# A change to a kernel

A Trainium2 kernel in Tile for eight cores. Each change is traced through the code before it is run; then its result is given, and at the end why.

## The inputs

From the reference program:

~~~python
kernel_name = 'mk_macaron_d1_jaxref_r8_8e3625'
~~~

The reference program's inputs, by name, type and shape, before any split over the cores:

~~~text
L0_attn_hidden_states: bfloat16 [8, 256, 128]
L0_attn_Wq: bfloat16 [128, 128]
L0_attn_Wk: bfloat16 [128, 128]
L0_attn_Wv: bfloat16 [128, 128]
L0_attn_Wg: bfloat16 [128, 128]
L0_attn_Wo: bfloat16 [128, 128]
L0_attn_lepe_w: bfloat16 [128, 1, 5]
L0_attn_lepe_b: bfloat16 [128]
L0_ffn_Wr: bfloat16 [128, 8]
L0_ffn_br: bfloat16 [8]
L0_ffn_W1: bfloat16 [8, 128, 512]
L0_ffn_b1: bfloat16 [8, 512]
L0_ffn_W2: bfloat16 [8, 512, 128]
L0_ffn_b2: bfloat16 [8, 128]
~~~

## The kernel

This version passes the check below.

~~~python
import numpy as np
import concourse.bass as bass
import concourse.tile as tile
from concourse import mybir
BF = mybir.dt.bfloat16
F32 = mybir.dt.float32
U32 = mybir.dt.uint32
ALU = mybir.AluOpType
ACTF = mybir.ActivationFunctionType
AX = mybir.AxisListType
ET = mybir.EngineType
P = 128
S = 256
E = 8
EPS = 1e-5
def input_shard_spec():
    return {"L0_attn_hidden_states": (("core_a", "core_b", "hbm"), None, None)}
def _tables():
    import ml_dtypes
    ident = np.eye(P, dtype=np.float32)
    rt = np.zeros((P, P), np.float32)
    for h in range(8):
        for j in range(8):
            rt[h * 16 + 8 + j, h * 16 + j] = -1.0
            rt[h * 16 + j, h * 16 + 8 + j] = 1.0
    inv = 1.0 / 10000.0 ** (np.arange(0, 16, 2, dtype=np.float32) / 16)
    fr = np.arange(S, dtype=np.float32)[:, None] * inv[None, :]
    emb = np.concatenate([fr, fr], axis=-1)
    cos, sin = np.cos(emb), np.sin(emb)
    cosT = np.tile(cos.T, (8, 1)) * 0.25
    sinT = np.tile(sin.T, (8, 1)) * 0.25
    tk = np.stack([cos, sin], axis=1).reshape(2, P, 32).transpose(1, 0, 2)
    tf = np.stack([cos[:, :8], sin[:, :8]], axis=1).reshape(2, P, 16).transpose(1, 0, 2)
    head = np.arange(P) // 16
    mask = (head[:, None] == head[None, :]).astype(np.float32)
    mask8 = (head[:, None] == np.arange(8)[None, :]).astype(np.float32)
    sel8 = ((np.arange(P) % 8)[:, None] == (np.arange(16) % 8)[None, :]).astype(np.float32)
    iota8 = np.tile(np.arange(8, dtype=np.float32), (P, 1))
    sub = ident.copy()
    sub[P - 1, :] = -1.0
    sub[P - 1, P - 1] = 0.0
    cb = np.concatenate([sub, ident, rt, tk.reshape(P, 64), mask], axis=1)
    cf = np.concatenate([iota8, ident, tf.reshape(P, 32), mask8, sel8, cosT, sinT], axis=1)
    return np.ascontiguousarray(cb.astype(ml_dtypes.bfloat16)), np.ascontiguousarray(cf.astype(np.float32))
def kernel(tc: tile.TileContext, ins: dict, outs: list) -> None:
    nc = tc.nc
    x_d = ins["L0_attn_hidden_states"]
    out = outs[0]
    cb_np, cf_np = _tables()
    cb_d = nc.inline_tensor(cb_np, name="cb")
    cf_d = nc.inline_tensor(cf_np, name="cf")
    with (
        tc.sbuf_pool(name="w", bufs=1) as wp,
        tc.sbuf_pool(name="a", bufs=1) as ap,
        tc.sbuf_pool(name="h", bufs=8) as hp,
        tc.psum_pool(name="ph", bufs=4) as php,
        tc.psum_pool(name="py", bufs=2) as pyp,
        tc.psum_pool(name="pm", bufs=1) as pmp,
        tc.psum_pool(name="pj", bufs=1) as pjp,
        tc.manual_schedule(engines={ET.PE, ET.DVE, ET.Activation, ET.SP, ET.Pool}),
    ):
        x = ap.tile([P, 2, P], BF, name="x")
        nc.sync.dma_start(out=x[:], in_=x_d[:, :, :].rearrange("o (t p) d -> p (o t) d", t=2))
        zt = wp.tile([P, 512], BF, name="zt")
        nc.vector.memset(zt[:], 0.0)
        b2 = wp.tile([P, P], BF, name="b2")
        nc.vector.memset(b2[:], 0.0)
        cb = wp.tile([P, cb_np.shape[1]], BF, name="cb")
        cf = wp.tile([P, cf_np.shape[1]], F32, name="cf")
        sub = cb[:, 0:128]
        ident = cb[:, 128:256]
        irt = cb[:, 128:384]
        tok_t = cb[:, 384:448]
        mask = cb[:, 448:576]
        iota8 = cf[:, 0:8]
        ident32 = cf[:, 8:136]
        tokf = cf[:, 136:168]
        mask8 = cf[:, 168:176]
        sel16 = cf[:, 176:192]
        trigT = cf[:, 192:704].rearrange("p (a s) -> p a s", a=2)
        W1r = wp.tile([P, E, 512], BF, name="W1r")
        W1b = wp.tile([P, E, 512], BF, name="W1b")
        W1 = wp.tile([P, E, 512], BF, name="W1")
        W2 = wp.tile([P, E, 4, P], BF, name="W2")
        w1_d = ins["L0_ffn_W1"]
        w2_d = ins["L0_ffn_W2"]
        wr_d = ins["L0_ffn_Wr"]
        Wrr = wp.tile([P, E], BF, name="Wrr")
        Wrb = wp.tile([P, E], BF, name="Wrb")
        Wrh = wp.tile([P, E], BF, name="Wrh")
        Wrl = wp.tile([P, E], BF, name="Wrl")
        Wraw = wp.tile([P, 5, P], BF, name="Wraw")
        lw = wp.tile([P, 5], BF, name="lw")
        lb = wp.tile([P, 1], BF, name="lb")
        nc.vector.memset(Wrb[:], 0.0)
        nc.scalar.dma_start(out=cb[:, 0:256], in_=cb_d[:, 0:256])
        nc.gpsimd.dma_start(out=Wrr[0 : P - 1, :], in_=wr_d[0 : P - 1, :])
        nc.gpsimd.dma_start(out=Wrr[P - 1 : P, :], in_=ins["L0_ffn_br"][:].rearrange("(o e) -> o e", o=1))
        nc.gpsimd.dma_start(out=Wrb[0 : P - 1, :], in_=wr_d[P - 1 : P, :].to_broadcast([P - 1, E]))
        nc.gpsimd.dma_start(
            out=W1[P - 1 : P, :, :], in_=ins["L0_ffn_b1"][:, :].rearrange("(o e) h -> o e h", o=1)
        )
        nc.gpsimd.dma_start(out=b2[0:E, :], in_=ins["L0_ffn_b2"][:, :])
        nc.gpsimd.dma_start(out=lw[:], in_=ins["L0_attn_lepe_w"][:, :, :].rearrange("c o k -> c (o k)"))
        nc.gpsimd.dma_start(out=lb[:], in_=ins["L0_attn_lepe_b"][:].rearrange("(c o) -> c o", o=1))
        def ld1(e):
            nc.sync.dma_start(out=W1r[:, e, :], in_=w1_d[e, :, :])
            if e != 3:
                nc.sync.dma_start(out=W1b[:, e, :], in_=w1_d[e, P - 1 : P, :].to_broadcast([P, 512]))
        def ld2(e):
            nc.sync.dma_start(out=W2[:, e, :, :], in_=w2_d[e, :, :].rearrange("(p c) d -> p c d", c=4))
        ld1(0)
        ld1(1)
        ld2(0)
        nc.sync.dma_start(out=cf[:, 0:8], in_=cf_d[:, 0:8])
        ld1(2)
        ld1(3)
        ld2(1)
        ld1(4)
        ld1(5)
        ld2(2)
        ld1(6)
        ld2(3)
        ld1(7)
        for e in range(4, E):
            ld2(e)
        for i, n in enumerate(("Wq", "Wk", "Wv", "Wg", "Wo")):
            nc.sync.dma_start(out=Wraw[:, i, :], in_=ins["L0_attn_" + n][:, :])
        nc.sync.dma_start(out=cb[:, 256:], in_=cb_d[:, 256:])
        nc.sync.dma_start(out=cf[:, 8:192], in_=cf_d[:, 8:192])
        nc.sync.dma_start(out=cf[:, 192:], in_=cf_d[:, 192:])
        ones = wp.tile([P, P], BF, name="ones")
        nc.vector.memset(ones[:], 1.0)
        ctok = wp.tile([P, 8], BF, name="ctok")
        nc.vector.memset(ctok[:], float(S) / P)
        epst = wp.tile([P, 1], F32, name="epst")
        nc.vector.memset(epst[:], EPS)
        xn1 = ap.tile([P, 2, P], BF, name="xn1")
        xn3 = ap.tile([P, 2, P], BF, name="xn3")
        nc.vector.memset(xn1[:, :, P - 1 :], 1.0)
        nc.vector.memset(xn3[:, :, P - 1 :], 1.0)
        aT = ap.tile([P, S + 4], BF, name="aT")
        nc.vector.memset(aT[:, 0:2], 0.0)
        nc.vector.memset(aT[:, 2 + S :], 0.0)
        junk = pjp.tile([P, 512], F32, name="junk")
        def warm(n, w=512):
            for _ in range(n):
                nc.tensor.matmul(junk[:, 0:w], lhsT=zt[:, 0:P], rhs=zt[:, 0:w], start=True, stop=True)
        def sub_w1(e):
            eng = nc.gpsimd if e in (5, 6) else nc.vector
            eng.tensor_tensor(
                out=W1[0 : P - 1, e, :], in0=W1r[0 : P - 1, e, :], in1=W1b[0 : P - 1, e, :], op=ALU.subtract
            )
        class LN:
            def __init__(self, nm, src, dst, width):
                self.src, self.dst, self.w = src, dst, width
                self.st = ap.tile([P, 2, 6], F32, name=nm + "st")
                self.mv = ap.tile([P, 2, 2], F32, name=nm + "mv")
                self.sd = ap.tile([P, 2], F32, name=nm + "sd")
                self.rs = ap.tile([P, 2], F32, name=nm + "rs")
            def stats(self, t):
                nc.vector.bn_stats(self.st[:, t, :], self.src[t])
            def aggr(self, t):
                nc.vector.bn_aggr(self.mv[:, t, :], self.st[:, t, :])
            def sqrt(self, t0, t1):
                nc.scalar.activation(self.sd[:, t0:t1], self.mv[:, t0:t1, 1], ACTF.Sqrt, bias=epst[:])
            def recip(self, t0, t1):
                nc.vector.reciprocal(self.rs[:, t0:t1], self.sd[:, t0:t1])
            def norm(self, t):
                nc.vector.tensor_scalar(
                    self.dst[:, t, 0 : self.w], self.src[t][:, 0 : self.w],
                    self.mv[:, t, 0:1], self.rs[:, t : t + 1], op0=ALU.subtract, op1=ALU.mult,
                )
        class Router:
            def __init__(self, nm, xT):
                self.xT = xT
                mk = lambda s, n, d=F32: ap.tile(s, d, name=nm + n)
                self.mx = mk([P, 2, E], "mx")
                self.ix = mk([P, 2, E], "ix", U32)
                self.th = mk([P, 2, E], "th")
                self.om = mk([P, 2, E + 1], "om")
                nc.vector.memset(self.om[:, :, E:], -2.0 * E)
                self.eq = mk([P, 2, E], "eq")
                self.sm = mk([P, 2], "sm")
                self.ixf = mk([P, 2], "ixf")
                self.gate = mk([P, 2, E], "gate")
                self.gb = mk([P, 2, P], "gb", BF)
                self.gT = mk([P, 2, P], "gT", BF)
                nc.vector.memset(self.gb[:], 0.0)
            def logits(self, ts):
                self.pl = (pmp if ts[0] == 0 else pjp).tile([P, 2, E], F32, name="pm" if ts[0] == 0 else "junk")
                for t in ts:
                    sl = self.xT[:, t * P : (t + 1) * P]
                    nc.tensor.matmul(self.pl[:, t, :], lhsT=sl, rhs=Wrh[:], start=True, stop=False)
                    nc.tensor.matmul(self.pl[:, t, :], lhsT=sl, rhs=Wrl[:], start=False, stop=True)
            def steps(self, ts, joint):
                r = slice(ts[0], ts[-1] + 1)
                n = len(ts)
                om, th, pl, sm, eq = self.om, self.th, self.pl, self.sm, self.eq
                bc = lambda v: v.rearrange("p (t o) -> p t o", o=1).to_broadcast([P, n, E])
                def top():
                    for t in ts:
                        nc.vector.max(self.mx[:, t, :], pl[:, t, :])
                    if joint:
                        for t in ts:
                            nc.vector.max_index(self.ix[:, t, :], self.mx[:, t, :], pl[:, t, :])
                        nc.vector.tensor_tensor(out=th[:, r, :], in0=pl[:, r, :], in1=bc(self.mx[:, r, 0]), op=ALU.subtract)
                def index():
                    if not joint:
                        for t in ts:
                            nc.vector.max_index(self.ix[:, t, :], self.mx[:, t, :], pl[:, t, :])
                def tanh():
                    if joint:
                        nc.scalar.activation(th[:, r, :], th[:, r, :], ACTF.Tanh, scale=-1.0)
                    else:
                        for t in ts:
                            nc.scalar.activation(
                                th[:, t, :], pl[:, t, :], ACTF.Tanh, bias=self.mx[:, t, 0:1], scale=-1.0
                            )
                def ixf():
                    nc.vector.tensor_copy(self.ixf[:, r], self.ix[:, r, 0])
                def equal():
                    nc.vector.tensor_tensor(
                        out=eq[:, r, :], in0=iota8.rearrange("p (o e) -> p o e", o=1).to_broadcast([P, n, E]),
                        in1=bc(self.ixf[:, r]), op=ALU.is_equal,
                    )
                def gates():
                    for dst in (self.gate[:, r, :], self.gb[:, r, 0:E]):
                        nc.vector.tensor_tensor(out=dst, in0=eq[:, r, :], in1=bc(sm[:, r]), op=ALU.mult)
                return [
                    top,
                    tanh,
                    index,
                    ixf,
                    equal,
                    lambda: nc.vector.tensor_scalar(om[:, r, 0:E], th[:, r, :], 0.25, 0.25, op0=ALU.mult, op1=ALU.add),
                    lambda: nc.vector.reciprocal(om[:, r, 0:E], om[:, r, 0:E]),
                    lambda: nc.vector.tensor_reduce(sm[:, r], om[:, r, :], axis=AX.X, op=ALU.add),
                    lambda: nc.vector.reciprocal(sm[:, r], sm[:, r]),
                    gates,
                ]
            def gT_pe(self, ts, pool=pmp, name="pm"):
                self.pg = pool.tile([P, 2, P], BF, name=name)
                for t in ts:
                    nc.tensor.transpose(self.pg[:, t, :], self.gb[:, t, :], ident)
            def gT_ev(self, ts, copy=nc.vector.tensor_copy):
                a, b = ts[0], ts[-1] + 1
                copy(self.gT[:, a:b, :], self.pg[:, a:b, :])
            def b2_pe(self, ts, pool=pmp, name="pm"):
                self.pbb = pool.tile([P, 2, P], F32, name=name)
                for t in ts:
                    nc.tensor.matmul(self.pbb[:, t, :], lhsT=self.gT[:, t, :], rhs=b2[:], start=True, stop=True)
            def b2_add(self, acc, ts):
                a, b = ts[0], ts[-1] + 1
                nc.vector.tensor_tensor(out=acc[:, a:b, :], in0=self.pbb[:, a:b, :], in1=acc[:, a:b, :], op=ALU.add)
        xT1 = ap.tile([P, S], BF, name="xT1")
        xT3 = ap.tile([P, S], BF, name="xT3")
        r1 = Router("r1", xT1)
        r3 = Router("r3", xT3)
        x1 = ap.tile([P, 2, P], F32, name="x1")
        ln1 = LN("l1", [x[:, 0, :], x[:, 1, :]], xn1, P - 1)
        warm(8)
        ln1.stats(0)
        ln1.stats(1)
        ln1.aggr(0)
        ln1.sqrt(0, 1)
        ln1.aggr(1)
        ln1.sqrt(1, 2)
        ln1.recip(0, 1)
        ln1.recip(1, 2)
        ln1.norm(0)
        ln1.norm(1)
        sub_w1(0)
        pt = pmp.tile([P, 2, P], BF, name="pm")
        for t in range(2):
            nc.tensor.transpose(pt[:, t, :], xn1[:, t, :], ident)
        warm(1, 256)
        wr32 = wp.tile([P, E], F32, name="wr32")
        nc.vector.tensor_tensor(out=wr32[:], in0=Wrr[:], in1=Wrb[:], op=ALU.subtract)
        for t in range(2):
            nc.vector.tensor_copy(xT1[:, t * P : (t + 1) * P], pt[:, t, :])
        nc.vector.tensor_scalar(Wrh[:], wr32[:], 0.5, None, op0=ALU.mult)
        sub_w1(1)
        nc.vector.scalar_tensor_tensor(Wrl[:], wr32[:], 0.5, Wrh[:], op0=ALU.mult, op1=ALU.subtract)
        hs = {}
        def up1(e):
            h = hp.tile([P, 4, S], BF, name="h1")
            for hf in range(2):
                ph = php.tile([P, 2, S], F32, name="ph")
                for c in range(2):
                    nc.tensor.matmul(
                        ph[:, c, :], lhsT=W1[:, e, 2 * hf + c :: 4], rhs=xT1[:], start=True, stop=True
                    )
                nc.scalar.activation(h[:, 2 * hf : 2 * hf + 2, :], ph[:], ACTF.Gelu)
            hs[e] = h
        def down1(e):
            h = hs.pop(e)
            if e % 2:
                py = [pjp.tile([P, P], F32, name="junk"), pmp.tile([P, P], F32, name="pm")]
            else:
                py = [pyp.tile([P, P], F32, name="py") for t in range(2)]
            for t in range(2):
                for c in range(4):
                    nc.tensor.matmul(
                        py[t][:], lhsT=h[:, c, t * P : (t + 1) * P], rhs=W2[:, e, c, :],
                        start=(c == 0), stop=(c == 3),
                    )
            return py
        def comb1(e, py, ts=(0, 1)):
            for t in ts:
                nc.vector.scalar_tensor_tensor(
                    x1[:, t, :], py[t][:], r1.gate[:, t, e : e + 1], (x if e == 0 else x1)[:, t, :],
                    op0=ALU.mult, op1=ALU.add,
                )
        diag = wp.tile([P, 5, P], BF, name="diag")
        W4 = wp.tile([P, 4, P], BF, name="W4")
        Wqo = wp.tile([P, 4, P], BF, name="Wqo")
        Wl = wp.tile([P, 4, P], BF, name="Wl")
        Wk32 = wp.tile([P, 2, P], F32, name="Wk32")
        up1(0)
        r1.logits((0, 1))
        st = r1.steps((0, 1), True)
        st[0]()
        st[1]()
        sub_w1(2)
        up1(1)
        st[2]()
        st[3]()
        ps3 = php.tile([P, 512], F32, name="ph")
        nc.tensor.matmul(ps3[:], lhsT=sub, rhs=W1r[:, 3, :], start=True, stop=True)
        nc.vector.tensor_copy(W1[0 : P - 1, 3, :], ps3[0 : P - 1, :])
        py0 = down1(0)
        up1(2)
        st[5]()
        st[4]()
        st[6]()
        sub_w1(4)
        for f in st[7:]:
            f()
        up1(3)
        py1 = down1(1)
        sub_w1(5)
        sub_w1(6)
        for j in range(5):
            nc.gpsimd.tensor_tensor(
                out=diag[:, j, :], in0=ident, in1=lw[:, j : j + 1].to_broadcast([P, P]), op=ALU.mult
            )
        comb1(0, py0)
        comb1(1, py1)
        for e in range(2, E):
            if e + 2 < E:
                up1(e + 2)
            if e == 2:
                r1.gT_pe((0, 1), php, "ph")
                r1.gT_ev((0, 1))
            if e == 3:
                r1.b2_pe((0, 1), php, "ph")
                r1.b2_add(x1, (0, 1))
                sub_w1(7)
            py = down1(e)
            if e < E - 1:
                comb1(e, py)
        pwa = php.tile([P, 4, P], F32, name="ph")
        nc.tensor.matmul(pwa[:, 0:2, :], lhsT=Wraw[:, 1, :], rhs=irt, start=True, stop=True)
        nc.tensor.matmul(pwa[:, 2, :], lhsT=Wraw[:, 2, :], rhs=ident, start=True, stop=True)
        nc.tensor.matmul(pwa[:, 3, :], lhsT=Wraw[:, 3, :], rhs=ident, start=True, stop=True)
        pwb = php.tile([P, 4, P], F32, name="ph")
        nc.tensor.matmul(pwb[:, 0:2, :], lhsT=Wraw[:, 0, :], rhs=irt, start=True, stop=True)
        nc.tensor.matmul(pwb[:, 2, :], lhsT=Wraw[:, 4, :], rhs=ident, start=True, stop=True)
        nc.tensor.matmul(pwb[:, 3, :], lhsT=Wraw[:, 2, :], rhs=diag[:, 4, :], start=True, stop=True)
        pwc = php.tile([P, 4, P], F32, name="ph")
        nc.tensor.matmul(pwc[:], lhsT=Wraw[:, 2, :], rhs=diag[:, 0:4, :], start=True, stop=True)
        xa = ap.tile([P, 2, P], F32, name="xa")
        ln2 = LN("l2", [x1[:, 0, :], x1[:, 1, :]], xa, P)
        comb1(E - 1, py, (0,))
        comb1(E - 1, py, (1,))
        ln2.stats(0)
        ln2.stats(1)
        ln2.aggr(0)
        ln2.sqrt(0, 1)
        ln2.aggr(1)
        ln2.sqrt(1, 2)
        ln2.recip(0, 1)
        ln2.recip(1, 2)
        ln2.norm(0)
        ln2.norm(1)
        nc.scalar.copy(W4[:], pwa[:])
        nc.scalar.copy(Wqo[:], pwb[:])
        pwo = [pjp.tile([P, P], F32, name="junk")]
        def resid(t):
            nc.tensor.matmul(pwo[t][:], lhsT=ident32, rhs=x1[:, t, :], start=True, stop=False)
        resid(0)
        junk = php.tile([P, 512], F32, name="ph")
        warm(3, 512)
        warm(1, 256)
        pts = [pmp.tile([P, P], F32, name="pm"), pyp.tile([P, P], F32, name="py")]
        pCK = pyp.tile([P, 32], F32, name="py")
        pC = pCK[:, 0:16].rearrange("p (a j) -> p a j", a=2)
        for t in range(2):
            nc.tensor.transpose(pts[t][:], xa[:, t, :], ident32)
        for t in range(2):
            nc.tensor.matmul(
                pCK[:, 0:16], lhsT=xa[:, t, :], rhs=tokf[:, t * 16 : t * 16 + 16], start=(t == 0), stop=(t == 1)
            )
        aTf = aT[:, 2 : 2 + S]
        aL = ap.tile([P, S], BF, name="aL")
        Cs = ap.tile([P, 2, 2, 8], BF, name="Cs")
        km = ap.tile([P, 2, 2, P], BF, name="km")
        vv = ap.tile([P, 2, P], BF, name="vv")
        kvb = ap.tile([P, P], BF, name="kvb")
        qm32 = ap.tile([P, 2, 2, P], F32, name="qm32")
        qmb = ap.tile([P, 2, 2, P], BF, name="qmb")
        qml = ap.tile([P, 2, 2, P], BF, name="qml")
        ks = ap.tile([P, 1], F32, name="ks")
        kj = ap.tile([P, 16], F32, name="kj")
        ksh = ap.tile([P, 8], BF, name="ksh")
        ksl = ap.tile([P, 8], BF, name="ksl")
        gS = ap.tile([P, S], BF, name="gS")
        lgT = ap.tile([P, S], BF, name="lgT")
        rec = ap.tile([P, 2, 8], F32, name="rec")
        ot = ap.tile([P, 2, P], BF, name="ot")
        oT = ap.tile([P, 2, P], BF, name="oT")
        tok = [slice(t * P, (t + 1) * P) for t in range(2)]
        nc.vector.tensor_copy(Wl[:], pwc[:])
        for t in range(2):
            nc.scalar.copy(aTf[:, tok[t]], pts[t][:])
            nc.vector.tensor_tensor(out=aL[:, tok[t]], in0=pts[t][:], in1=aTf[:, tok[t]], op=ALU.subtract)
        nc.scalar.copy(Cs[:, :, 0, :], pC)
        nc.vector.tensor_tensor(out=Cs[:, :, 1, :], in0=pC, in1=Cs[:, :, 0, :], op=ALU.subtract)
        pk = []
        k32 = ap.tile([P, 2, P], F32, name="k32")
        def kproj(t):
            pkt = (php, pmp)[t].tile([P, 2, P], F32, name=("ph", "pm")[t])
            nc.tensor.matmul(pkt[:], lhsT=aTf[:, tok[t]], rhs=W4[:, 0:2, :], start=True, stop=True)
            pk.append(pkt)
        def kmul(t):
            if t:
                nc.scalar.copy(k32[:], pk[t][:])
            (nc.vector, nc.gpsimd)[t].tensor_tensor(
                out=km[:, t, :, :].rearrange("p a (h d) -> p a h d", h=8),
                in0=(pk[0], k32)[t][:].rearrange("p a (h d) -> p a h d", h=8),
                in1=tok_t[:, t * 32 : t * 32 + 32].rearrange("p (a o d) -> p a o d", a=2, o=1)
                .to_broadcast([P, 2, 8, 16]),
                op=ALU.mult,
            )
        pv = pyp.tile([P, 2, P], F32, name="py")
        pqs = []
        def qproj(t):
            pq = php.tile([P, 2, P], F32, name="ph")
            for a in range(2):
                nc.tensor.matmul(pq[:, a, :], lhsT=Wqo[:, a, :], rhs=aTf[:, tok[t]], start=True, stop=False)
                nc.tensor.matmul(pq[:, a, :], lhsT=Wqo[:, a, :], rhs=aL[:, tok[t]], start=False, stop=True)
            pqs.append(pq)
        def qmul(t):
            nc.vector.tensor_tensor(out=qm32[:, t, :, :], in0=pqs[t][:], in1=trigT[:, :, tok[t]], op=ALU.mult)
        kproj(0)
        kproj(1)
        kmul(0)
        kmul(1)
        qproj(0)
        for a in range(2):
            nc.tensor.matmul(pCK[:, 16:32], lhsT=W4[:, a, :], rhs=Cs[:, a, :, :], start=(a == 0), stop=(a == 1))
        for u in range(2):
            nc.tensor.matmul(pv[:, u, :], lhsT=aTf[:, tok[u]], rhs=W4[:, 2, :], start=True, stop=True)
        qproj(1)
        qmul(0)
        nc.vector.scalar_tensor_tensor(
            kj[:], pCK[:, 16:32], 1.0, sel16, op0=ALU.mult, op1=ALU.mult, accum_out=ks[:]
        )
        nc.scalar.copy(vv[:], pv[:])
        qmul(1)
        nc.vector.tensor_scalar(ksh[:], mask8, ks[:], None, op0=ALU.mult)
        for t in range(2):
            nc.scalar.copy(qmb[:, t, :, :], qm32[:, t, :, :])
        pg = php.tile([P, S], F32, name="ph")
        nc.tensor.matmul(pg[:], lhsT=W4[:, 3, :], rhs=aTf, start=True, stop=True)
        nc.scalar.copy(gS[:], pg[:])
        pl = php.tile([P, S], F32, name="ph")
        pn = [php.tile([P, P], F32, name="ph") for t in range(2)]
        pkv = pyp.tile([P, P], F32, name="py")
        def lepe(j):
            lhsT = Wl[:, j, :] if j < 4 else Wqo[:, 3, :]
            nc.tensor.matmul(pl[:], lhsT=lhsT, rhs=aT[:, j : j + S], start=(j == 0), stop=(j == 4))
        def vsum(t):
            for u in range(2):
                nc.tensor.matmul(pn[t][:], lhsT=ones[:], rhs=vv[:, u, :], start=(u == 0), stop=False)
        def kv(t):
            for a in range(2):
                nc.tensor.matmul(
                    pkv[:], lhsT=km[:, t, a, :], rhs=vv[:, t, :], start=(t + a == 0), stop=(t + a == 2)
                )
        lepe(0)
        lepe(1)
        kv(0)
        vsum(0)
        kv(1)
        lepe(2)
        lepe(3)
        lepe(4)
        nc.vector.tensor_tensor(out=qml[:, 0, :, :], in0=qm32[:, 0, :, :], in1=qmb[:, 0, :, :], op=ALU.subtract)
        nc.vector.scalar_tensor_tensor(ksl[:], mask8, ks[:], ksh[:], op0=ALU.mult, op1=ALU.subtract)
        nc.vector.tensor_tensor(out=kvb[:], in0=pkv[:], in1=mask, op=ALU.mult)
        nc.gpsimd.tensor_tensor(out=qml[:, 1, :, :], in0=qm32[:, 1, :, :], in1=qmb[:, 1, :, :], op=ALU.subtract)
        pd = [pyp.tile([P, 8], F32, name="py"), pmp.tile([P, 8], F32, name="pm")]
        def num(t):
            for a in range(2):
                nc.tensor.matmul(pn[t][:], lhsT=qmb[:, t, a, :], rhs=kvb[:], start=False, stop=(a == 1))
        def den(t):
            nc.tensor.matmul(pd[t][:], lhsT=ones[:], rhs=ctok[:], start=True, stop=False)
            for q, k in ((qmb, ksh), (qmb, ksl), (qml, ksh)):
                for a in range(2):
                    nc.tensor.matmul(
                        pd[t][:], lhsT=q[:, t, a, :], rhs=k[:], start=False, stop=(q is qml and a == 1)
                    )
        leb = ap.tile([P, S], BF, name="leb")
        nc.scalar.activation(leb[:], pl[:], ACTF.Identity, bias=lb[:])
        for t in range(2):
            nc.gpsimd.tensor_tensor(out=lgT[:, tok[t]], in0=leb[:, tok[t]], in1=gS[:, tok[t]], op=ALU.mult)
        x2 = ap.tile([P, 2, P], F32, name="x2")
        pwo.append(php.tile([P, P], F32, name="ph"))
        den(0)
        num(0)
        vsum(1)
        den(1)
        num(1)
        resid(1)
        po = [pyp.tile([P, P], BF, name="py"), pyp.tile([P, P], BF, name="py")]
        ln3 = LN("l3", [p[:] for p in pwo], xn3, P - 1)
        def recip(t):
            nc.vector.reciprocal(rec[:, t, :], pd[t][:])
        def over(t):
            nc.vector.tensor_tensor(
                out=ot[:, t, :].rearrange("p (h d) -> p h d", h=8),
                in0=pn[t][:].rearrange("p (h d) -> p h d", h=8),
                in1=rec[:, t, :].rearrange("p (h o) -> p h o", o=1).to_broadcast([P, 8, 16]),
                op=ALU.mult,
            )
            nc.tensor.transpose(po[t][:], ot[:, t, :], ident)
        def project(t):
            nc.vector.tensor_tensor(out=oT[:, t, :], in0=po[t][:], in1=gS[:, tok[t]], op=ALU.mult)
            nc.tensor.matmul(pwo[t][:], lhsT=oT[:, t, :], rhs=Wqo[:, 2, :], start=False, stop=True)
        def gated_lepe(t):
            nc.tensor.matmul(pwo[t][:], lhsT=lgT[:, tok[t]], rhs=Wqo[:, 2, :], start=False, stop=False)
        recip(0)
        over(0)
        recip(1)
        gated_lepe(0)
        over(1)
        project(0)
        gated_lepe(1)
        project(1)
        junk = php.tile([P, 512], F32, name="ph")
        warm(5)
        ln3.stats(0)
        ln3.aggr(0)
        ln3.sqrt(0, 1)
        ln3.stats(1)
        ln3.aggr(1)
        ln3.sqrt(1, 2)
        ln3.recip(0, 1)
        ln3.norm(0)
        ln3.recip(1, 2)
        x3 = ap.tile([P, 2, P], F32, name="x3")
        x3b = ap.tile([P, 2, P], F32, name="x3b")
        x3c = ap.tile([P, P], F32, name="x3c")
        pt0 = pmp.tile([P, P], BF, name="pm")
        nc.tensor.transpose(pt0[:], xn3[:, 0, :], ident)
        nc.vector.tensor_copy(x2[:, 0, :], pwo[0][:])
        nc.vector.tensor_copy(xT3[:, 0:P], pt0[:])
        ln3.norm(1)
        nc.vector.tensor_copy(x2[:, 1, :], pwo[1][:])
        hs2 = {}
        def up2(u):
            t, e = divmod(u, E)
            h = hp.tile([P, 4, P], BF, name="h2")
            ph = php.tile([P, 4, P], F32, name="ph")
            for c in range(4):
                nc.tensor.matmul(
                    ph[:, c, :], lhsT=W1[:, e, c::4], rhs=xT3[:, t * P : (t + 1) * P], start=True, stop=True
                )
            hs2[u] = h, ph
            if u != 1:
                up2_act(u)
        def up2_act(u):
            h, ph = hs2[u]
            nc.scalar.activation(h[:], ph[:], ACTF.Gelu)
        def down2(u):
            t, e = divmod(u, E)
            h, _ = hs2.pop(u)
            if u == 2 or (u >= 11 and u % 4 == 3):
                py = pmp.tile([P, P], F32, name="pm")
            elif u >= 5 and u % 4 == 1:
                py = pjp.tile([P, P], F32, name="junk")
            else:
                py = pyp.tile([P, P], F32, name="py")
            for c in range(4):
                nc.tensor.matmul(py[:], lhsT=h[:, c, :], rhs=W2[:, e, c, :], start=(c == 0), stop=(c == 3))
            return py
        mine = [ap.tile([P, P], BF, name=f"mine{t}") for t in range(2)]
        every0 = ap.tile([64, 8, 2 * P], BF, name="every0")
        every1 = [ap.tile([32, 8, 2 * P], BF, name=f"every1{h}") for h in range(2)]
        def comb2(u, py):
            t, e = divmod(u, E)
            g = r3.gate[:, t, e : e + 1]
            if e == 1:
                nc.vector.tensor_scalar(x3b[:, t, :], py[:], g, None, op0=ALU.mult)
                return
            acc = x3b if e % 2 == 1 else x3
            nc.vector.scalar_tensor_tensor(
                x3c[:] if u == 2 * E - 1 else acc[:, t, :], py[:], g, (x2 if e == 0 else acc)[:, t, :], op0=ALU.mult, op1=ALU.add
            )
        def join(t, out):
            nc.vector.tensor_tensor(out=out, in0=x3[:, t, :], in1=x3c[:] if t else x3b[:, t, :], op=ALU.add)
        def store(t, h, every, q):
            n = 2 * every.shape[0]
            lo = t * P + h * n
            q.dma_start(
                out=out[:, lo : lo + n, :].rearrange("r (p a) d -> p r (a d)", a=2), in_=every[:]
            )
        def bcast(cc, every, src, sem):
            return cc.remote_dma_broadcast_einops(
                every[:], src, remote_sem=sem, repeat="R (p a) f -> S p R (a f)", sizes={"a": 2}
            )
        def send(t):
            if t == 0:
                with tc.collective(replica_groups=[list(range(8))], shared_outs=[every0[:]], sems=1) as cc:
                    (recv,) = cc.sems
                    inc = bcast(cc, every0, mine[0][:], recv)
                    cc.wait_inc(recv, inc, acquire=[every0[:]])
                store(0, 0, every0, nc.sync)
                return
            with tc.collective(replica_groups=[list(range(8))], shared_outs=[e[:] for e in every1], sems=2) as cc:
                incs = [bcast(cc, every1[h], mine[1][h * 64 : h * 64 + 64, :], cc.sems[h]) for h in range(2)]
                for h in range(2):
                    cc.wait_inc(cc.sems[h], incs[h], acquire=[every1[h][:]])
            for h in range(2):
                store(1, h, every1[h], nc.sync)
        up2(0)
        r3.logits((0,))
        s0 = r3.steps((0,), False)
        up2(1)
        pt1 = pyp.tile([P, P], BF, name="py")
        nc.tensor.transpose(pt1[:], xn3[:, 1, :], ident)
        s0[0]()
        s0[2]()
        s0[1]()
        up2_act(1)
        s0[3]()
        nc.vector.tensor_copy(xT3[:, P:], pt1[:])
        s0[4]()
        up2(2)
        up2(3)
        r3.logits((1,))
        s1 = r3.steps((1,), False)
        ups = {u: (u + 4,) for u in range(3, 8)} | {8: (12, 13), 9: (14,), 10: (15,)}
        s0[5]()
        s1[0]()
        s0[6]()
        s1[2]()
        s1[1]()
        pys = []
        for u in range(3):
            pys.append(down2(u))
            up2(u + 4)
        s0[7]()
        s1[3]()
        s0[8]()
        s1[4]()
        s0[9]()
        comb2(0, pys[0])
        s1[5]()
        comb2(1, pys[1])
        s1[6]()
        comb2(2, pys[2])
        s1[7]()
        for u in range(3, 2 * E):
            py = down2(u)
            for n in ups.get(u, ()):
                up2(n)
            if u == 5:
                r3.gT_pe((0, 1))
            if u == 7:
                r3.b2_pe((0, 1))
            comb2(u, py)
            if u == 3:
                s1[8]()
            if u == 4:
                s1[9]()
            if u == 5:
                r3.gT_ev((0, 1))
            if u == 7:
                r3.b2_add(x3, (0,))
                r3.b2_add(x2, (1,))
                join(0, mine[0][:])
                send(0)
        join(1, mine[1][:])
        send(1)
~~~

## The check

Each version is built for the chip and then run in the instruction-level simulator with its race detector on. The run must end, and the outputs must be finite and agree with the reference within bounds. A version can fail by a data race, a semaphore race, a deadlock, NaN or inf, wrong values, a read of memory that it has not written, or a refusal by the build. The simulator fills memory that was never written with NaN and refuses most reads of bytes that still belong to an earlier tile. Tile gives a tile its slot at its first write; tiles of one tag take their slots in the order in which the code first writes them, while other ready work may be reordered; a deadlock over slots is found when the kernel is built.

## Change 1, to the kernel above

~~~diff
--- before.py
+++ after.py
@@ -425,12 +425,10 @@
         for t in range(2):
             nc.scalar.copy(aTf[:, tok[t]], pts[t][:])
             nc.vector.tensor_tensor(out=aL[:, tok[t]], in0=pts[t][:], in1=aTf[:, tok[t]], op=ALU.subtract)
-        nc.scalar.copy(Cs[:, :, 0, :], pC)
-        nc.vector.tensor_tensor(out=Cs[:, :, 1, :], in0=pC, in1=Cs[:, :, 0, :], op=ALU.subtract)
         pk = []
         k32 = ap.tile([P, 2, P], F32, name="k32")
         def kproj(t):
-            pkt = (php, pmp)[t].tile([P, 2, P], F32, name=("ph", "pm")[t])
+            pkt = php.tile([P, 2, P], F32, name="ph")
             nc.tensor.matmul(pkt[:], lhsT=aTf[:, tok[t]], rhs=W4[:, 0:2, :], start=True, stop=True)
             pk.append(pkt)
         def kmul(t):
@@ -455,21 +453,24 @@
             nc.vector.tensor_tensor(out=qm32[:, t, :, :], in0=pqs[t][:], in1=trigT[:, :, tok[t]], op=ALU.mult)
         kproj(0)
         kproj(1)
+        nc.scalar.copy(Cs[:, :, 0, :], pC)
         kmul(0)
         kmul(1)
+        nc.vector.tensor_tensor(out=Cs[:, :, 1, :], in0=pC, in1=Cs[:, :, 0, :], op=ALU.subtract)
         qproj(0)
-        for a in range(2):
-            nc.tensor.matmul(pCK[:, 16:32], lhsT=W4[:, a, :], rhs=Cs[:, a, :, :], start=(a == 0), stop=(a == 1))
         for u in range(2):
             nc.tensor.matmul(pv[:, u, :], lhsT=aTf[:, tok[u]], rhs=W4[:, 2, :], start=True, stop=True)
         qproj(1)
+        for a in range(2):
+            nc.tensor.matmul(pCK[:, 16:32], lhsT=W4[:, a, :], rhs=Cs[:, a, :, :], start=(a == 0), stop=(a == 1))
         qmul(0)
         nc.vector.scalar_tensor_tensor(
             kj[:], pCK[:, 16:32], 1.0, sel16, op0=ALU.mult, op1=ALU.mult, accum_out=ks[:]
         )
         nc.scalar.copy(vv[:], pv[:])
         qmul(1)
-        nc.vector.tensor_scalar(ksh[:], mask8, ks[:], None, op0=ALU.mult)
+        nc.gpsimd.tensor_scalar(ksh[:], mask8, ks[:], None, op0=ALU.mult)
+        nc.gpsimd.scalar_tensor_tensor(ksl[:], mask8, ks[:], ksh[:], op0=ALU.mult, op1=ALU.subtract)
         for t in range(2):
             nc.scalar.copy(qmb[:, t, :, :], qm32[:, t, :, :])
         pg = php.tile([P, S], F32, name="ph")
@@ -498,7 +499,6 @@
         lepe(3)
         lepe(4)
         nc.vector.tensor_tensor(out=qml[:, 0, :, :], in0=qm32[:, 0, :, :], in1=qmb[:, 0, :, :], op=ALU.subtract)
-        nc.vector.scalar_tensor_tensor(ksl[:], mask8, ks[:], ksh[:], op0=ALU.mult, op1=ALU.subtract)
         nc.vector.tensor_tensor(out=kvb[:], in0=pkv[:], in1=mask, op=ALU.mult)
         nc.gpsimd.tensor_tensor(out=qml[:, 1, :, :], in0=qm32[:, 1, :, :], in1=qmb[:, 1, :, :], op=ALU.subtract)
         pd = [pyp.tile([P, 8], F32, name="py"), pmp.tile([P, 8], F32, name="pm")]
@@ -535,23 +535,26 @@
                 in1=rec[:, t, :].rearrange("p (h o) -> p h o", o=1).to_broadcast([P, 8, 16]),
                 op=ALU.mult,
             )
+        def turn(t):
             nc.tensor.transpose(po[t][:], ot[:, t, :], ident)
+            nc.vector.tensor_tensor(out=oT[:, t, :], in0=po[t][:], in1=gS[:, tok[t]], op=ALU.mult)
         def project(t):
-            nc.vector.tensor_tensor(out=oT[:, t, :], in0=po[t][:], in1=gS[:, tok[t]], op=ALU.mult)
             nc.tensor.matmul(pwo[t][:], lhsT=oT[:, t, :], rhs=Wqo[:, 2, :], start=False, stop=True)
         def gated_lepe(t):
             nc.tensor.matmul(pwo[t][:], lhsT=lgT[:, tok[t]], rhs=Wqo[:, 2, :], start=False, stop=False)
         recip(0)
         over(0)
         recip(1)
+        turn(0)
         gated_lepe(0)
         over(1)
         project(0)
         gated_lepe(1)
+        junk = php.tile([P, 512], F32, name="ph")
+        ln3.stats(0)
+        turn(1)
         project(1)
-        junk = php.tile([P, 512], F32, name="ph")
         warm(5)
-        ln3.stats(0)
         ln3.aggr(0)
         ln3.sqrt(0, 1)
         ln3.stats(1)
~~~

### Trace

1. The hunks, in order.
   - (a) The `Cs` hi copy and lo subtract leave their early place; `kproj` takes both tiles from tag `ph`, so `pm` loses one tile.
   - (b) The `Cs` copy now follows `kproj(1)` on ScalarE, and the `Cs` subtract follows `kmul(1)` on VectorE. The `pCK[:, 16:32]` matmuls move behind `qproj(1)`.
   - (c) `ksh` and `ksl` become GpSimd instructions; the VectorE `ksl` goes.
   - (d) `over` is split into `over` and `turn`. The `oT` multiply moves from `project` to `turn`, `ln3.stats(0)` precedes `turn(1)`, and the junk tile call moves up.

2. Tag `ph`, four slots, by first write: pwa, pwb, pwc, junk, k0, k1, q0, q1, pg, pl, pn0, pn1, pwo1, junk, then `up2(0)`, `up2(1)`, `up2(2)`. Does any first write wait on something behind it?
   - pwa, pwb and pwc are released by the `W4`, `Wqo` and `Wl` copies; all are coded before k0, on ScalarE or VectorE. The junk tile is released by the warm matmuls, which are earlier on TensorE.
   - pg needs `kmul(0)`; pl needs `nc.scalar.copy(k32[:], pk[t][:])`. That copy follows `Cs` on ScalarE, and `Cs` needs only the finished token matmul.
   - pn0 needs `qmul(0)`, pn1 `qmul(1)`, pwo1 the `gS` copy, the last junk the `leb` activation. pwo1 is released by the `x2[:, 1, :]` copy, which VectorE runs before any router step. Every release precedes its taker.

3. Tag `pm`: `pts[0]`, then `pd[1]`, then `pt0`. `pd[1]` needs only the `aL` subtract of t=0, long past. Tag `py`, by first write: `pts[1]`, pCK, pv, pkv, pd0, po0, po1. The last pCK read is the `kj` instruction. VectorE reaches it after `kmul(0)`, the `Cs` subtract and `qmul(0)`; it waits for the pCK matmuls, which TensorE issues before `kv(0)`. po1 needs `recip(0)`, done before `turn(1)`. No cycle over slots.

4. Can the pCK matmul damage `pC` before it is read? Its `start=(a == 0)` clears bits over the whole bank, but the Trainium skill's PSUM page says bits are cleared, not data, and columns 0:16 are already complete. The matmul also reads both halves of `Cs`, so the copy and subtract out of `pC` precede it by data dependency. The VectorE subtract itself waits for `Cs[:, :, 0, :]`, so the two readers do not meet in the bank. `kj` waits for the second matmul.

5. Are the new GpSimd operands legal? `mask8` is a slice of `cf` in SBUF, `ks` an SBUF [P, 1] float32 tile, and `ksh`, `ksl` SBUF bf16. No PSUM operand appears. `ks` is written by `accum_out=ks[:]` on VectorE before, so Tile orders the read by semaphore. `ksl` reads `ksh` of the same partitions, hence the same core, and Tile tracks that dependency too. Whether GpSimd accepts the scalar_tensor_tensor form is something the Trainium skill does not say; a small build risk remains.

6. GpSimd queue: `kmul(1)`, `ksh`, `ksl`, `qml[:, 1]`, two `lgT`. `ksh` waits for `kj`, which waits for TensorE's pCK matmul, none of which needs GpSimd's later work. `kv(1)` on TensorE needs `kmul(1)`, at the head. `den(0)` needs `ksh`, `ksl` and `qml[:, 0]`; `den(1)` needs `qml[:, 1]`. The values are the same expressions, so the high/low split is preserved.

7. The tail. TensorE: transpose 0, `gated_lepe(0)`, `project(0)`, `gated_lepe(1)`, transpose 1, `project(1)`, warm. VectorE: over 0, recip 1, oT 0, over 1, `stats(0)`, oT 1, `aggr(0)`.
   - Transpose 0 needs over 0; oT 0 needs transpose 0; `project(0)` needs oT 0; `stats(0)` needs `project(0)`, the closing matmul of `pwo[0]`. Transpose 1 needs over 1 only, and oT 1 follows.
   - Does `stats(0)` read a partial sum? `project(0)` with `stop=True` is coded before it, so the read sees the full sum.
   - `pwo[0]` and `pwo[1]` lie in separate banks (junk pool and s0), so `gated_lepe(1)` does not collide with `stats(0)`.
   - Both `turn` calls occur before their `project`, so `oT` is written before each read.

8. The junk tile is first written by `warm(5)`, after `project(1)`; moving its call changes no slot. `warm` reads the rebound name `junk`, still a live tile.

9. Nothing found fails. The riskiest access is a reuse of the pCK slot after the moved matmul, closed by `kj`, the last read of pCK, on VectorE with its own producer earlier on TensorE. The remaining doubt is the GpSimd scalar_tensor_tensor form. The forecast is a pass.

Verdict before the run: it passes the check (chance of passing: 83 in 100).

### Result

The version was refused by the build.

~~~text
ValueError: I-558: Engine Pool is invalid for TensorScalarPtr instruction. Must be DVE. A scalar_tensor_tensor runs only on the Vector engine (DVE), and the compiler refuses the program. Use nc.vector.scalar_tensor_tensor
~~~

## Trying a fix

The message rejects a `TensorScalarPtr` instruction on engine Pool and says that a `scalar_tensor_tensor` runs only on DVE. Hunk (c) adds the only such call: `nc.gpsimd.scalar_tensor_tensor(ksl[:], mask8, ks[:], ksh[:], ...)`. Step 5 left this form as an open doubt and did not decide it. The operands are SBUF tiles, so their place is not the fault; the engine is. All other printed `scalar_tensor_tensor` calls use `nc.vector`. The repair forms `mask8 * ks - ksh` on VectorE before `den(0)`. The place that hunk (c) emptied, behind the `qml[:, 0]` subtract, suits best: there VectorE does not wait for the GpSimd `ksh` before that subtract. The message's wording covers the `scalar_tensor_tensor` form, so `nc.gpsimd.tensor_scalar` for `ksh` stays.

~~~diff
--- before.py
+++ after.py
@@ -471,5 +471,4 @@
         qmul(1)
         nc.gpsimd.tensor_scalar(ksh[:], mask8, ks[:], None, op0=ALU.mult)
-        nc.gpsimd.scalar_tensor_tensor(ksl[:], mask8, ks[:], ksh[:], op0=ALU.mult, op1=ALU.subtract)
         for t in range(2):
             nc.scalar.copy(qmb[:, t, :, :], qm32[:, t, :, :])
@@ -500,4 +499,5 @@
         lepe(4)
         nc.vector.tensor_tensor(out=qml[:, 0, :, :], in0=qm32[:, 0, :, :], in1=qmb[:, 0, :, :], op=ALU.subtract)
+        nc.vector.scalar_tensor_tensor(ksl[:], mask8, ks[:], ksh[:], op0=ALU.mult, op1=ALU.subtract)
         nc.vector.tensor_tensor(out=kvb[:], in0=pkv[:], in1=mask, op=ALU.mult)
         nc.gpsimd.tensor_tensor(out=qml[:, 1, :, :], in0=qm32[:, 1, :, :], in1=qmb[:, 1, :, :], op=ALU.subtract)
~~~

The instruction returns to the engine that the passing kernel used, so the refusal should go. VectorE now waits for `ksh` on GpSimd, which follows `kmul(1)` and waits for `kj`; both depend only on work coded earlier, so no cycle arises. No tile or slot changes. What remains is a second refusal that the first hid, chiefly of the GpSimd `tensor_scalar` with a pointer scalar, or a fault in the reordered tail. A pass is more likely. Chance of passing: 87 in 100.

The patched version passed the check.

The pass confirms that the refusal came from the GpSimd `scalar_tensor_tensor` alone, and that the build accepts `nc.gpsimd.tensor_scalar` for `ksh`; the patched version was not run on a chip. The patch cures the fault for the check. It gives up the move of `ksl` to GpSimd, and VectorE now waits there for the GpSimd `ksh`. The emptied GpSimd line was another place for the VectorE call; that place was not run.

## Why change 1 failed

The engine decides the case, whatever the operands and the order of events: a scalar_tensor_tensor is accepted on VectorE only. The rule comes from the build's message. Before the change, `ksh` and `ksl` were both VectorE instructions, which kept them within it. The run of the patched version bounds the rule: the `tensor_scalar` that forms `ksh`, with the pointer scalar `ks`, builds and passes on GpSimd.

On a chip. The build refuses this version, so no program exists and nothing reaches a chip.

The trace in hindsight. Step 5 went wrong. It reached the deciding line and asked whether GpSimd accepts the form, but called the rest "a small build risk". It checked memory space and data dependency, then let the engine question go as minor. Step 9 left the form as a remaining doubt and still forecast a pass.

The printed code gave a hint. Before the change, every scalar_tensor_tensor in the kernel, in `Wrl`, `comb1`, `kj`, `ksl` and `comb2`, is written on `nc.vector`, while the GpSimd compute calls are all `tensor_tensor`. The diff thus put two instruction kinds on GpSimd for the first time. The pattern does not prove a rule: of the two, the patched version keeps the `tensor_scalar` on GpSimd and passes. It did make the engine question the largest doubt in the diff.

Step 9 was right that the reuse of the pCK slot was closed and that the form was the doubt left over, but it gave too little weight to a question that no line had closed.

To carry over. When a change moves an instruction to another engine, check that this engine takes that instruction kind at all: a scalar_tensor_tensor runs only on VectorE, so moving one to GpSimd is refused by the build even with legal SBUF operands.
